# A change to a kernel

A Trainium2 kernel in Tile for eight cores. Each change is traced through the code before it is run; then its result is given, and at the end why.

## The inputs

From the reference program:

~~~python
kernel_name = 'mk_adj_preln_d1_adj_r2_a94aad'
_drawn_inputs = setup_float32
def setup_float32(seed: int=0):
    np.random.seed(seed)
    _w = jnp.asarray
    def _rec_inputs():
        import jax
        import jax.numpy as jnp
        _gk = jax.random.key(0)
        x = 7.22e-05 + 1 * jax.random.normal(jax.random.fold_in(_gk, 1), (8, 1024, 512), jnp.float32)
        _a = jax.random.bernoulli(jax.random.fold_in(_gk, 2), 0.015625, (8, 1024, 1024))
        _a = jnp.logical_or(_a, jnp.swapaxes(_a, -1, -2))
        _a = jnp.logical_or(_a, jnp.eye(1024, dtype=bool))
        _af = _a.astype(jnp.float32)
        _af = _af * jax.random.uniform(jax.random.fold_in(_gk, 3), (8, 1024, 1024), jnp.float32, 0.05, 4.42607)
        adj = _af
        return (x, adj)
    x, adj = _rec_inputs()
    def _L0_gnn_setup():
        import jax, jax.numpy as jnp
        import numpy as np
        NUM_HEADS = 16
        key = jax.random.key(0)
        ks = jax.random.split(key, 7)
        B, N, D = (16, 256, 512)
        return {'x': jax.random.normal(ks[0], (B, N, D), dtype=jnp.float32), 'spatial_encoding': jax.random.normal(ks[1], (B, N, N), dtype=jnp.float32), 'edge_encoding': jax.random.normal(ks[2], (B, N, N), dtype=jnp.float32), 'Wq': jax.random.normal(ks[3], (D, D), dtype=jnp.float32) * D ** (-0.5), 'Wk': jax.random.normal(ks[4], (D, D), dtype=jnp.float32) * D ** (-0.5), 'Wv': jax.random.normal(ks[5], (D, D), dtype=jnp.float32) * D ** (-0.5), 'Wo': jax.random.normal(ks[6], (D, D), dtype=jnp.float32) * D ** (-0.5)}
    _L0_gnn_all = _L0_gnn_setup()
    _L0_gnn_in = {k: v for k, v in _L0_gnn_all.items() if k in ('Wq', 'Wk', 'Wv', 'Wo')}
    del _L0_gnn_all
    return {'x': x, 'adj': adj, 'L0_gnn_Wq': _L0_gnn_in['Wq'], 'L0_gnn_Wk': _L0_gnn_in['Wk'], 'L0_gnn_Wv': _L0_gnn_in['Wv'], 'L0_gnn_Wo': _L0_gnn_in['Wo']}
def setup_float32(seed=0):
    import zlib
    import numpy as np
    out = dict(_drawn_inputs(seed))
    spreads = {}
    factors = {'L0_gnn_Wq': 3.331, 'L0_gnn_Wk': 3.282}
    for name, (base, spread) in spreads.items():
        noise = np.random.default_rng([zlib.crc32(name.encode()), seed]).standard_normal(out[name].shape)
        drawn = base * np.exp(spread * noise) if base else spread * noise
        out[name] = jnp.asarray(drawn.astype(out[name].dtype))
    for name, factor in factors.items():
        out[name] = (out[name] * factor).astype(out[name].dtype)
    return out
def setup_inputs():
    return {k: jnp.asarray(v).astype(jnp.bfloat16) for k, v in setup_float32(0).items()}
~~~

## The kernel

This version passes the check below.

~~~python
from concourse import mybir
import concourse.bass as bass
import concourse.masks as masks
BF = mybir.dt.bfloat16
F32 = mybir.dt.float32
ACTF = mybir.ActivationFunctionType
ALU = mybir.AluOpType
ET_ = mybir.EngineType
N, D, H, HD = 1024, 512, 16, 32
NT = N // 128
KT = D // 128
HG = 4
CH = 256
NCH = N // CH
SCALE = D ** -0.5
EPS = 1e-5
LAG = 5
FIRST_AV = 10
TAIL = 12
ADJ_AT = (16, 20, 24, 28, 32, 36, 40, 44)
ADJ_MAX, REC_MIN, REC_MAX = 16.0, 1e-30, 1e13
OPEN_AT = 50
def input_shard_spec():
    ax = ("core_a", "core_b", "hbm")
    return {"x": (ax, None, None), "adj": (ax, None, None)}
def kernel(tc, ins, outs):
    nc = tc.nc
    x, adj = ins["x"], ins["adj"]
    out = outs[0]
    with (
        tc.sbuf_pool(name="const", bufs=1) as cp,
        tc.psum_pool(name="ps_s", bufs=2) as ps_s,
        tc.psum_pool(name="ps_a", bufs=1) as ps_a,
        tc.psum_pool(name="ps_m", bufs=1) as ps_m,
    ):
        xs = cp.tile([128, NT, D], BF, name="xs")
        xr = x[0].rearrange("(t p) d -> p t d", p=128)
        wall = cp.tile([128, 4, KT, D], BF, name="wall")
        wraw = {nm: wall[:, i] for i, nm in enumerate(("Wk", "Wq", "Wv", "Wo"))}
        wr = {nm: ins["L0_gnn_" + nm][:, :].rearrange("(t p) d -> p t d", p=128) for nm in wraw}
        adjs = cp.tile([128, NT, N], BF, name="adjs")
        ar = adj[0].rearrange("(t p) m -> p t m", p=128)
        for i in range(2):
            nc.sync.dma_start(out=xs[:, 2 * i:2 * i + 2, :], in_=xr[:, 2 * i:2 * i + 2, :])
        for nm in ("Wk", "Wq"):
            nc.sync.dma_start(out=wraw[nm][:, 0, :], in_=wr[nm][:, 0, :])
        nc.sync.dma_start(out=xs[:, 4:8, :], in_=xr[:, 4:8, :])
        nc.sync.dma_start(out=wraw["Wv"], in_=wr["Wv"])
        nc.sync.dma_start(out=adjs[:, 0:2, :], in_=ar[:, 0:2, :])
        nc.sync.dma_start(out=adjs[:, 2:4, :], in_=ar[:, 2:4, :])
        for nm in ("Wk", "Wq"):
            nc.sync.dma_start(out=wraw[nm][:, 1:4, :], in_=wr[nm][:, 1:4, :])
        for c in (2, 3):
            nc.sync.dma_start(out=adjs[:, 2 * c:2 * c + 2, :], in_=ar[:, 2 * c:2 * c + 2, :])
        nc.sync.dma_start(out=wraw["Wo"], in_=wr["Wo"])
        warm = cp.tile([128, 512], BF, name="warm")
        nc.gpsimd.memset(warm[:], 0.0)
        ident = cp.tile([128, 128], BF, name="ident")
        masks.make_identity(nc, ident[:])
        Vx = [cp.tile([128, H, HD + 1], BF, name=f"V{t}") for t in range(NT)]
        for t in range(NT):
            nc.gpsimd.memset(Vx[t][:, :, HD:HD + 1], 1.0)
        hT = [[cp.tile([128, 2, 512], BF, name=f"hT{h}{k}") for k in range(2)] for h in range(2)]
        hn = [cp.tile([128, D], BF, name=f"hn{t}") for t in range(NT)]
        wkq = [cp.tile([128, 2, KT, 128], BF, name=f"wkq{g}") for g in range(HG)]
        wT = {nm: cp.tile([128, KT, D], BF, name="T" + nm) for nm in ("Wv", "Wo")}
        qT = [cp.tile([128, N], BF, name=f"qT{g}") for g in range(HG)]
        kT = [cp.tile([128, N], BF, name=f"kT{g}") for g in range(HG)]
        ET = [cp.tile([128, NT, CH], BF, name=f"ET{c}") for c in range(NCH)]
        recs = cp.tile([128, NT, H], F32, name="recs")
        good = cp.tile([128, NT * H + NT], BF, name="good")
        ones = cp.tile([128, 16], BF, name="ones")
        nc.gpsimd.memset(ones[:], 1.0)
        flag_all = cp.tile([1, 8, 16], F32, name="flag_all")
        flag_i = cp.tile([1, 1], mybir.dt.int32, name="flag_i")
        with (
            tc.sbuf_pool(name="work", bufs=2) as wp,
            tc.sbuf_pool(name="pp", bufs=12) as pp,
            tc.manual_schedule(engines={ET_.PE, ET_.Activation, ET_.DVE, ET_.Pool, ET_.SP}),
        ):
            def dummy(n, pool=None, name="misc"):
                p = (pool or ps_m).tile([128, 512], F32, name=name)
                for i in range(n):
                    nc.tensor.matmul(p[:], warm[:, 0:128], warm[:], start=True, stop=True, skip_group_check=True)
            sts = [cp.tile([128, 4, 6], F32, name=f"st{hf}") for hf in range(2)]
            def bn(t):
                nc.vector.bn_stats(sts[t // 4][:, t % 4, :], xs[:, t, :])
            def ln_stats(hf):
                ts = range(hf * 4, hf * 4 + 4)
                st = sts[hf]
                mv = wp.tile([128, 4, 2], F32, name="mv")
                for j, t in enumerate(ts):
                    nc.vector.bn_aggr(mv[:, j, :], st[:, j, :])
                ve = wp.tile([128, 4], F32, name="ve")
                nc.vector.tensor_scalar(ve[:], mv[:, :, 1], EPS, None, op0=ALU.add)
                sd = wp.tile([128, 4], F32, name="sd")
                nc.scalar.activation(sd[:], ve[:], ACTF.Sqrt)
                rs = wp.tile([128, 4], F32, name="rs")
                nc.vector.reciprocal(rs[:], sd[:])
                return mv, rs
            def ln_norm(hf, mv, rs, on_act, on_pool):
                nb = wp.tile([128, 4], F32, name="nb")
                nc.vector.scalar_tensor_tensor(nb[:], mv[:, :, 0], -1.0, rs[:], op0=ALU.mult, op1=ALU.mult)
                for j in range(4):
                    t = hf * 4 + j
                    if j in on_act:
                        nc.scalar.activation(hn[t][:], xs[:, t, :], ACTF.Identity, bias=nb[:, j:j + 1],
                                             scale=rs[:, j:j + 1])
                    else:
                        eng = nc.gpsimd if j in on_pool else nc.vector
                        eng.tensor_scalar(hn[t][:], xs[:, t, :], rs[:, j:j + 1], nb[:, j:j + 1],
                                          op0=ALU.mult, op1=ALU.add)
            def trans_h(hf, evac1):
                ps = [ps_m.tile([128, 2, 512], BF, name="misc"), ps_a.tile([128, 2, 512], BF, name="po")]
                for j in range(4):
                    for kt in range(KT):
                        nc.tensor.transpose(ps[kt // 2][:, kt % 2, j * 128:(j + 1) * 128],
                                            hn[hf * 4 + j][:, kt * 128:(kt + 1) * 128], ident[:])
                nc.vector.tensor_scalar(hT[hf][0][:], ps[0][:], 0.0, None, op0=ALU.max)
                evac1(hT[hf][1][:], ps[1][:])
            def relu_act(o, i):
                nc.scalar.activation(o, i, ACTF.Relu)
            def relu_dve(o, i):
                nc.vector.tensor_scalar(o, i, 0.0, None, op0=ALU.max)
            bank = {"pool": (ps_m, "misc")}
            done = {(0, 0, 0), (1, 0, 0)}
            def bank_tile(shape, dt):
                pool, name = bank["pool"]
                return pool.tile(shape, dt, name=name)
            def job_kq(g, copy=nc.vector.tensor_copy):
                p = {}
                def step(i):
                    if i == 0:
                        p[0] = bank_tile([128, 2, KT, 128], BF)
                    nm = ("Wk", "Wq")[i]
                    for kt in range(KT):
                        nc.tensor.transpose(p[0][:, i, kt, :], wraw[nm][:, g, kt * 128:(kt + 1) * 128], ident[:])
                    if i == 1:
                        copy(wkq[g][:], p[0][:])
                return [lambda i=i: step(i) for i in range(2)]
            def job_trans(nm, kh, copy=nc.vector.tensor_copy):
                p = {}
                def step(k2):
                    if k2 == 0:
                        p[0] = bank_tile([128, 2, 512], BF)
                    kt = kh * 2 + k2
                    for ot in range(KT):
                        nc.tensor.transpose(p[0][:, k2, ot * 128:(ot + 1) * 128],
                                            wraw[nm][:, ot, kt * 128:(kt + 1) * 128], ident[:])
                    if k2 == 1:
                        copy(wT[nm][:, kh * 2:kh * 2 + 2, :], p[0][:])
                return [lambda i=i: step(i) for i in range(2)]
            def job_proj(which, g, hf):
                p = {}
                dst = (kT, qT)[which]
                def step(kt):
                    if kt == 0:
                        p[0] = bank_tile([128, 512], F32)
                    nc.tensor.matmul(p[0][:], wkq[g][:, which, kt, :], hT[hf][kt // 2][:, kt % 2, :],
                                     start=kt == 0, stop=kt == KT - 1)
                    if kt == KT - 1:
                        nc.vector.tensor_copy(dst[g][:, hf * 512:(hf + 1) * 512], p[0][:])
                        done.add((which, g, hf))
                return [lambda i=i: step(i) for i in range(KT)]
            def job_v(t):
                p = {}
                def step(kt):
                    if kt == 0:
                        p[0] = bank_tile([128, H, HD], F32)
                    nc.tensor.matmul(p[0][:], hT[t // 4][kt // 2][:, kt % 2, (t % 4) * 128:(t % 4 + 1) * 128],
                                     wT["Wv"][:, kt, :], start=kt == 0, stop=kt == KT - 1)
                    if kt == KT - 1:
                        nc.vector.tensor_copy(Vx[t][:, :, 0:HD], p[0][:])
                        done.add(("v", t))
                return [lambda i=i: step(i) for i in range(KT)]
            def make_E(c):
                p = ps_s.tile([128, NT, CH], BF, name="s")
                for mt in range(NT):
                    for j in range(2):
                        nc.tensor.transpose(p[:, mt, j * 128:(j + 1) * 128],
                                            adjs[:, 2 * c + j, mt * 128:(mt + 1) * 128], ident[:])
                nc.scalar.activation(ET[c][:], p[:], ACTF.Exp, scale=2.0)
            def run(job):
                for s in job:
                    s()
            bank["pool"] = (ps_s, "s")
            dummy(8)
            for t in range(4):
                bn(t)
            mv0, rs0 = ln_stats(0)
            run(job_kq(0, copy=nc.scalar.copy))
            ln_norm(0, mv0, rs0, (2,), (3,))
            bn(4)
            bn(5)
            dummy(3, ps_s, "s")
            trans_h(0, relu_act)
            run(job_trans("Wv", 0, nc.scalar.copy))
            bn(6)
            bn(7)
            pk = ps_m.tile([128, 512], F32, name="misc")
            pq = ps_a.tile([128, 512], F32, name="po")
            for w, p in ((0, pk), (1, pq)):
                for kt in range(KT):
                    nc.tensor.matmul(p[:], wkq[0][:, w, kt, :], hT[0][kt // 2][:, kt % 2, :],
                                     start=kt == 0, stop=kt == KT - 1)
            mv1, rs1 = ln_stats(1)
            nc.scalar.copy(qT[0][:, 0:512], pq[:])
            nc.vector.tensor_copy(kT[0][:, 0:512], pk[:])
            ln_norm(1, mv1, rs1, (), (3,))
            BLK = [(0, 256), (256, 256), (512, 256), (768, 256), (768, 128), (896, 128)]
            phases = ([(c, 0) for c in range(NCH)] + [(c, g) for g in range(1, HG) for c in (0, 1)]
                      + [(c, g) for c in (2, 4, 5) for g in range(1, HG)])
            tiles = [(c, g, tp, h) for c, g in phases for tp in range(NT * BLK[c][1] // 512) for h in range(4)]
            units = [tiles[i:i + 3] for i in range(0, len(tiles), 3)]
            NU = len(units)
            fill = []
            fill.append([2, job_proj(0, 0, 1)])
            fill += [[4, job_trans("Wv", 1)]]
            for t, d in zip(range(NT), (8, 9, 9, 10, 11, 12, 12, 13)):
                fill.append([d, job_v(t)])
                if t == 4:
                    fill.append([10, job_proj(1, 0, 1)])
            for g in range(1, HG):
                d = 20 + 10 * (g - 1)
                fill += [[d, job_kq(g)], [d, job_proj(0, g, 0)], [d, job_proj(1, g, 0)], [d, job_proj(0, g, 1)]]
            fill += [[46, job_trans("Wo", 0)], [46, job_trans("Wo", 1)]]
            for g in range(1, HG):
                fill.append([47 + 5 * g, job_proj(1, g, 1)])
            E_AT = {1: 0, 5: 1, 10: 2, 15: 3}
            state = {"P": {}, "po": None, "oT": {}, "frac": 0.0}
            def geom(c, tp):
                n0, w = BLK[c]
                nk = 512 // w
                return n0, w, [tp * nk + k for k in range(nk)]
            def do_S(u):
                needed = {k for c, g, tp, h in units[u] for m in geom(c, tp)[2]
                          for k in ((0, g, m // 4), (1, g, BLK[c][0] // 512))}
                while not needed <= done:
                    one_step(u, True)
                ps = ps_s.tile([128, 3, 512], F32, name="s")
                n = len(units[u])
                for k in range(4):
                    for j, (c, g, tp, h) in enumerate(units[u]):
                        n0, w, mts = geom(c, tp)
                        if k >= len(mts):
                            continue
                        mt = mts[k]
                        nc.tensor.matmul(ps[:, j, k * w:(k + 1) * w],
                                         kT[g][h * 32:(h + 1) * 32, mt * 128:(mt + 1) * 128],
                                         qT[g][h * 32:(h + 1) * 32, n0:n0 + w],
                                         start=k == 0, stop=k == len(mts) - 1, skip_group_check=True)
                P = pp.tile([128, 3, 512], BF, name="P")
                nc.scalar.activation(P[:, 0:n], ps[:, 0:n], ACTF.Exp, scale=SCALE)
                state["P"][u] = P
            def do_mult(u):
                P = state["P"][u]
                eng = nc.gpsimd if (u % 4 == 3 and u < NU - TAIL) else nc.vector
                j = 0
                while j < len(units[u]):
                    c, g, tp, h = units[u][j]
                    e = j
                    while e < len(units[u]) and units[u][e][:3] == (c, g, tp):
                        e += 1
                    n0, w, mts = geom(c, tp)
                    eb = ET[n0 // CH][:, mts[0]:mts[-1] + 1, n0 % CH:n0 % CH + w]
                    Pv = P[:, j:e].rearrange("p j (k n) -> p j k n", n=w)
                    if e - j > 1:
                        eng.tensor_tensor(Pv, Pv, eb.unsqueeze(1).to_broadcast([128, e - j, len(mts), w]),
                                          op=ALU.mult)
                    else:
                        eng.tensor_tensor(Pv[:, 0], Pv[:, 0], eb, op=ALU.mult)
                    j = e
            av = [(u, j) for u in range(NU) for j in range(len(units[u]))]
            def do_AV(it):
                left = 4
                while av and left and max(av[0][0] + (LAG if av[0][0] < NU - TAIL else 2), FIRST_AV) <= it:
                    u, j = av[0]
                    c, g, tp, h = units[u][j]
                    n0, w, mts = geom(c, tp)
                    if not {("v", m) for m in mts} <= done:
                        break
                    av.pop(0)
                    left -= 1
                    P = state["P"][u]
                    if tp == 0 and h == 0:
                        state["po"] = ps_a.tile([128, w // 128, 4, HD + 1], F32, name="po")
                    po = state["po"]
                    for k, mt in enumerate(mts):
                        for nt in range(w // 128):
                            nc.tensor.matmul(po[:, nt, h, :], P[:, j, k * w + nt * 128:k * w + nt * 128 + 128],
                                             Vx[mt][:, g * 4 + h, :],
                                             start=(mt == 0 and h == 0 and nt == 0),
                                             stop=(mt == NT - 1 and h == 3 and nt == w // 128 - 1),
                                             skip_group_check=True)
                    if mts[-1] == NT - 1 and h == 3:
                        end_phase(c, g)
                        break
            def end_phase(c, g):
                print("DBG end", c, g, state["it"], "fill", len(fill), [(j[0], len(j[1])) for j in fill[:6]])
                po = state["po"]
                ntn = BLK[c][1] // 128
                t0 = BLK[c][0] // 128
                rec = recs[:, t0:t0 + ntn, g * 4:g * 4 + 4]
                nc.vector.reciprocal(rec, po[:, :, :, HD])
                on = wp.tile([128, ntn, 4, HD], BF, name=f"on{ntn}")
                nc.vector.tensor_tensor(on[:], po[:, :, :, 0:HD],
                                        rec.unsqueeze(3).to_broadcast([128, ntn, 4, HD]), op=ALU.mult)
                add_job(1, 1, [lambda: phase_T(c, g, on)])
            later = []
            def add_job(wait, slack, job):
                later.append((state["it"] + wait, [state["it"] + wait + slack, job]))
            def release(it, force=False):
                for item in list(later):
                    if item[0] <= it or force:
                        later.remove(item)
                        at = 1 if fill and len(fill[0]) == 3 else 0
                        while at < len(fill) and fill[at][0] <= item[1][0]:
                            at += 1
                        fill.insert(at, item[1])
            oTt = [cp.tile([128, HG, 128], BF, name=f"oT{t}") for t in range(NT)]
            def phase_T(c, g, on):
                n0, w = BLK[c]
                ntn = w // 128
                p = bank_tile([128, ntn, 128], BF)
                for nt in range(ntn):
                    nc.tensor.transpose(p[:, nt, :], on[:, nt].rearrange("p h d -> p (h d)"), ident[:])
                for nt in range(ntn):
                    nc.vector.tensor_copy(oTt[n0 // 128 + nt][:, g, :], p[:, nt, :])
                if g == HG - 1 and c < len(BLK) - 1:
                    y = wp.tile([128, ntn, D], BF, name=f"y{ntn}")
                    for nt in range(ntn):
                        add_job(1, 2 + nt, job_out(c, nt, ntn, y))
            def job_out(c, nt, ntn, y):
                p = {}
                t = BLK[c][0] // 128 + nt
                def step(g):
                    if g == 0:
                        p[0] = bank_tile([128, 512], F32)
                    nc.tensor.matmul(p[0][:], oTt[t][:, g, :], wT["Wo"][:, g, :], start=g == 0, stop=g == HG - 1)
                    if g == HG - 1:
                        nc.vector.tensor_tensor(y[:, nt, :], p[0][:], xs[:, t, :], op=ALU.add)
                        if nt == ntn - 1:
                            sends.append((state["it"] + 1, c, y))
                return [lambda i=i: step(i) for i in range(HG)]
            def last_out(gs):
                t = NT - 1
                if gs[0] == 0:
                    state["fin"] = ps_s.tile([128, 512], F32, name="s")
                    nc.tensor.matmul(state["fin"][:], ident[:], xs[:, t, :], start=True, stop=False)
                for g in gs:
                    nc.tensor.matmul(state["fin"][:], oTt[t][:, g, :], wT["Wo"][:, g, :], start=False,
                                     stop=g == HG - 1)
                if gs[-1] == HG - 1:
                    y = wp.tile([128, 1, D], BF, name="y1")
                    nc.scalar.copy(y[:, 0, :], state["fin"][:])
                    exchange(len(BLK) - 1, y)
            sends = []
            land2 = cp.tile([128, 8, 2, D], BF, name="land2")
            adjv = adjs[:].rearrange("p t (h d) -> p t h d", h=2)
            wallv = wall[:].rearrange("p w (a t) d -> p (w a) t d", t=2)
            wallo = wall[:].rearrange("p w (a t) d -> p (w a) t d", t=1)
            slots_of = {0: adjv, 1: wallv, 2: land2[:], 4: wallo[:, 0:8], 5: wallo[:, 8:16]}
            outs_of = {0: adjs[:], 1: wall[:], 2: land2[:], 4: wall[:, 0:2], 5: wall[:, 2:4]}
            sem_of = {0: 0, 1: 1, 2: 2, 4: 0, 5: 1}
            state["cc"] = None
            def adj_step(i):
                u16 = mybir.dt.uint16
                f = land2[:].rearrange("p r t d -> p (r t d)").rearrange("p (t m) -> p t m", t=NT)
                if i < 4:
                    b = f[:, 2 * i:2 * i + 2, :]
                    nc.vector.tensor_scalar(b.bitcast(u16), adjs[:, 2 * i:2 * i + 2, :].bitcast(u16), 0x7FFF, None,
                                            op0=ALU.bitwise_and)
                    nc.vector.tensor_tensor(b[:, :, 0:512], b[:, :, 0:512], b[:, :, 512:1024], op=ALU.max)
                elif i < 6:
                    b = f[:, 4 * (i - 4):4 * (i - 4) + 4, :]
                    nc.vector.tensor_tensor(b[:, :, 0:256], b[:, :, 0:256], b[:, :, 256:512], op=ALU.max)
                elif i == 6:
                    for w in (128, 64):
                        nc.vector.tensor_tensor(f[:, :, 0:w], f[:, :, 0:w], f[:, :, w:2 * w], op=ALU.max)
                else:
                    am = wp.tile([128, NT], F32, name="am")
                    nc.vector.tensor_reduce(am[:], f[:, :, 0:64], axis=mybir.AxisListType.X, op=ALU.max)
                    le = wp.tile([128, NT], F32, name="le")
                    nc.vector.tensor_scalar(le[:], am[:], ADJ_MAX, None, op0=ALU.is_le)
                    nc.vector.scalar_tensor_tensor(good[:, NT * H:], am[:], 0.0, le[:], op0=ALU.is_gt, op1=ALU.mult)
            def flag():
                rf = recs[:].rearrange("p t h -> p (t h)")
                le = wp.tile([128, NT * H], F32, name="rle")
                nc.vector.tensor_scalar(le[:], rf, REC_MAX, None, op0=ALU.is_le)
                nc.vector.scalar_tensor_tensor(good[:, 0:NT * H], rf, REC_MIN, le[:], op0=ALU.is_ge, op1=ALU.mult)
                gm = wp.tile([128, 1], BF, name="gm")
                nc.vector.tensor_reduce(gm[:], good[:], axis=mybir.AxisListType.X, op=ALU.min)
                p = ps_m.tile([1, 16], F32, name="misc")
                nc.tensor.matmul(p[:], gm[:], ones[:], start=True, stop=True)
                mine = wp.tile([1, 16], F32, name="flag")
                nc.vector.tensor_scalar(mine[:], p[:], 127.5, None, op0=ALU.is_lt)
                cc = state["h"]
                inc = cc.remote_dma_broadcast_einops(flag_all[:], mine[:], remote_sem=cc.sems[2],
                                                     repeat="R p f -> S p R f")
                cc.wait_inc(cc.sems[2], inc, acquire=[flag_all[:]])
                nc.vector.tensor_reduce(flag_i[:], flag_all[:, :, 0], axis=mybir.AxisListType.X, op=ALU.max)
            def open_cc(blocks):
                if state["cc"]:
                    state["cc"].__exit__(None, None, None)
                state["cc"] = tc.collective(replica_groups=[list(range(8))],
                                            shared_outs=[outs_of[c] for c in blocks] + [flag_all[:]] * (len(blocks) == 2),
                                            sems=3)
                state["h"] = state["cc"].__enter__()
            def exchange(c, y):
                print("DBG exch", c, state["it"], NU)
                n0, w = BLK[c]
                cc = state["h"]
                recv = cc.sems[sem_of[c]]
                slots = slots_of[c]
                inc = cc.remote_dma_broadcast_einops(slots, y[:], remote_sem=recv, repeat="R p t d -> S p R t d")
                cc.wait_inc(recv, inc, acquire=[outs_of[c]])
                for r in range(8):
                    nc.sync.dma_start(out=out[r, n0:n0 + w].rearrange("(t p) d -> p t d", p=128), in_=slots[:, r])
                if c == 2:
                    open_cc((4, 5))
            banks = [(ps_m, "misc"), (ps_a, "po")]
            ended = {"misc": -1, "po": -1}
            def pick_bank(it):
                for b in banks[:2 if it < FIRST_AV - 1 else 1]:
                    if ended[b[1]] < it:
                        return b
                return None
            def one_step(it, force=False):
                job = fill[0]
                if len(job) == 2:
                    b = pick_bank(it) or (banks[0] if force else None)
                    if b is None:
                        return False
                    bank["pool"] = b
                    job.append(b[1])
                s = job[1].pop(0)
                if not job[1]:
                    fill.pop(0)
                    ended[job[2]] = it
                s()
                return True
            def run_fill(it):
                need, total = 0.0, 0
                for job in fill:
                    total += len(job[1])
                    need = max(need, total / max(1, job[0] - it))
                state["frac"] = min(state["frac"] + need, 4 if it < 12 else 2 if need < 2.3 else 3)
                while state["frac"] >= 1 and fill:
                    if not one_step(it):
                        break
                    state["frac"] -= 1
                if not fill:
                    state["frac"] = 0.0
            it = 0
            while it < NU or av or fill or later:
                state["it"] = it
                if it < NU:
                    do_S(it)
                if it == 1:
                    trans_h(1, relu_dve)
                if it in E_AT:
                    make_E(E_AT[it])
                do_AV(it)
                if it == NU:
                    last_out([0, 1])
                if it == OPEN_AT:
                    open_cc((0, 1, 2))
                if 0 < it <= NU:
                    release(it)
                    run_fill(it)
                elif it:
                    release(it, True)
                    while fill:
                        one_step(it, True)
                        release(it, True)
                for item in list(sends):
                    if item[0] <= it or it >= NU:
                        sends.remove(item)
                        exchange(*item[1:])
                if 0 < it <= NU:
                    do_mult(it - 1)
                if it in ADJ_AT:
                    adj_step(ADJ_AT.index(it))
                it += 1
            last_out([2, 3])
            flag()
            state["cc"].__exit__(None, None, None)
        fl = nc.values_load(flag_i[0:1, 0:1], min_val=0, max_val=1)
        with tc.If(fl != 0):
            exact(tc, x, ar, out, xs, qT, kT, Vx, wT["Wo"], ident, adjs, ps_s, ps_a, ps_m)
def exact(tc, x, ar, out, xs, qT, kT, Vx, woT, ident, land, ps_s, ps_a, ps_m):
    nc = tc.nc
    AX = mybir.AxisListType.X
    with tc.sbuf_pool(name="slow", bufs=2) as sp, tc.sbuf_pool(name="slow1", bufs=1) as sp1:
        y = sp1.tile([128, NT, D], BF, name="y")
        for t in range(NT):
            a2 = sp.tile([128, N], BF, name="a2")
            nc.sync.dma_start(out=a2[:], in_=ar[:, t, :])
            nc.vector.tensor_scalar(a2[:], a2[:], 2.0, None, op0=ALU.mult)
            on = sp.tile([128, H, HD], BF, name="on")
            for h in range(H):
                g, r = h // 4, (h % 4) * 32
                s = ps_s.tile([128, 2, 512], F32, name="s")
                for j in range(2):
                    nc.tensor.matmul(s[:, j], qT[g][r:r + 32, t * 128:(t + 1) * 128],
                                     kT[g][r:r + 32, j * 512:(j + 1) * 512], start=True, stop=True)
                a = sp.tile([128, N], F32, name="a")
                nc.vector.scalar_tensor_tensor(a[:], s[:].rearrange("p j n -> p (j n)"), SCALE, a2[:],
                                               op0=ALU.mult, op1=ALU.add)
                st = sp.tile([128, 6], F32, name="st")
                nc.vector.tensor_reduce(st[:, 0:1], a[:], axis=AX, op=ALU.max)
                nc.vector.tensor_reduce(st[:, 1:2], a[:], axis=AX, op=ALU.min)
                nc.vector.scalar_tensor_tensor(st[:, 2:3], st[:, 1:2], -1.0, st[:, 0:1], op0=ALU.mult, op1=ALU.max)
                nc.vector.tensor_scalar(st[:, 3:4], st[:, 0:1], -1.0, None, op0=ALU.mult)
                P = sp.tile([128, N], BF, name="P")
                nc.scalar.activation(P[:], a[:], ACTF.Exp, bias=st[:, 3:4], accum_out=st[:, 4:5])
                nc.vector.reciprocal(st[:, 5:6], st[:, 4:5])
                nc.vector.scalar_tensor_tensor(st[:, 5:6], st[:, 2:3], 0.0, st[:, 5:6], op0=ALU.is_gt, op1=ALU.mult)
                pt = ps_m.tile([128, NT, 128], BF, name="misc")
                for mt in range(NT):
                    nc.tensor.transpose(pt[:, mt, :], P[:, mt * 128:(mt + 1) * 128], ident[:])
                PT = sp.tile([128, NT, 128], BF, name="PT")
                nc.vector.tensor_copy(PT[:], pt[:])
                o = ps_a.tile([128, HD], F32, name="po")
                for mt in range(NT):
                    nc.tensor.matmul(o[:], PT[:, mt, :], Vx[mt][:, h, 0:HD], start=mt == 0, stop=mt == NT - 1)
                nc.vector.tensor_scalar(on[:, h, :], o[:], st[:, 5:6], None, op0=ALU.mult)
            ot = ps_m.tile([128, HG, 128], BF, name="misc")
            for g in range(HG):
                nc.tensor.transpose(ot[:, g, :], on[:, 4 * g:4 * g + 4, :].rearrange("p h d -> p (h d)"), ident[:])
            oT = sp.tile([128, HG, 128], BF, name="oT")
            nc.vector.tensor_copy(oT[:], ot[:])
            w = ps_a.tile([128, D], F32, name="po")
            for g in range(HG):
                nc.tensor.matmul(w[:], oT[:, g, :], woT[:, g, :], start=g == 0, stop=g == HG - 1)
            nc.vector.tensor_tensor(y[:, t, :], w[:], xs[:, t, :], op=ALU.add)
        slots = land[:].rearrange("p t (h d) -> p t h d", h=2)
        for c in range(NCH):
            with tc.collective(replica_groups=[list(range(8))], shared_outs=[land[:]], sems=1) as cc:
                inc = cc.remote_dma_broadcast_einops(slots, y[:, 2 * c:2 * c + 2, :], remote_sem=cc.sems[0],
                                                     repeat="R p t d -> S p R t d")
                cc.wait_inc(cc.sems[0], inc, acquire=[land[:]])
            for r in range(8):
                nc.sync.dma_start(out=out[r, c * CH:(c + 1) * CH].rearrange("(t p) d -> p t d", p=128),
                                  in_=slots[:, r])
~~~

## The check

Each version is built for the chip and then run in the instruction-level simulator with its race detector on. The run must end, and the outputs must be finite and agree with the reference within bounds. A version can fail by a data race, a semaphore race, a deadlock, NaN or inf, wrong values, a read of memory that it has not written, or a refusal by the build. The simulator fills memory that was never written with NaN and refuses most reads of bytes that still belong to an earlier tile. Tile gives a tile its slot at its first write; tiles of one tag take their slots in the order in which the code first writes them, while other ready work may be reordered; a deadlock over slots is found when the kernel is built.

## Change 1, to the kernel above

~~~diff
--- before.py
+++ after.py
@@ -15,11 +15,12 @@
 SCALE = D ** -0.5
 EPS = 1e-5
 LAG = 5
-FIRST_AV = 10
+FIRST_AV = 7
 TAIL = 12
+SLACK = 0.35
 ADJ_AT = (16, 20, 24, 28, 32, 36, 40, 44)
 ADJ_MAX, REC_MIN, REC_MAX = 16.0, 1e-30, 1e13
-OPEN_AT = 50
+OPEN_AT = 44
 def input_shard_spec():
     ax = ("core_a", "core_b", "hbm")
     return {"x": (ax, None, None), "adj": (ax, None, None)}
@@ -57,9 +58,10 @@
         nc.gpsimd.memset(warm[:], 0.0)
         ident = cp.tile([128, 128], BF, name="ident")
         masks.make_identity(nc, ident[:])
-        Vx = [cp.tile([128, H, HD + 1], BF, name=f"V{t}") for t in range(NT)]
-        for t in range(NT):
-            nc.gpsimd.memset(Vx[t][:, :, HD:HD + 1], 1.0)
+        Vx = [[cp.tile([128, 4, 4, HD + 1], BF, name=f"V{g}{q}") for q in range(2)] for g in range(HG)]
+        for g in range(HG):
+            for q in range(2):
+                nc.gpsimd.memset(Vx[g][q][:, :, :, HD:HD + 1], 1.0)
         hT = [[cp.tile([128, 2, 512], BF, name=f"hT{h}{k}") for k in range(2)] for h in range(2)]
         hn = [cp.tile([128, D], BF, name=f"hn{t}") for t in range(NT)]
         wkq = [cp.tile([128, 2, KT, 128], BF, name=f"wkq{g}") for g in range(HG)]
@@ -75,7 +77,7 @@
         flag_i = cp.tile([1, 1], mybir.dt.int32, name="flag_i")
         with (
             tc.sbuf_pool(name="work", bufs=2) as wp,
-            tc.sbuf_pool(name="pp", bufs=12) as pp,
+            tc.sbuf_pool(name="pp", bufs=9) as pp,
             tc.manual_schedule(engines={ET_.PE, ET_.Activation, ET_.DVE, ET_.Pool, ET_.SP}),
         ):
             def dummy(n, pool=None, name="misc"):
@@ -149,6 +151,7 @@
                                             wraw[nm][:, ot, kt * 128:(kt + 1) * 128], ident[:])
                     if k2 == 1:
                         copy(wT[nm][:, kh * 2:kh * 2 + 2, :], p[0][:])
+                        done.add((nm, kh))
                 return [lambda i=i: step(i) for i in range(2)]
             def job_proj(which, g, hf):
                 p = {}
@@ -162,17 +165,20 @@
                         nc.vector.tensor_copy(dst[g][:, hf * 512:(hf + 1) * 512], p[0][:])
                         done.add((which, g, hf))
                 return [lambda i=i: step(i) for i in range(KT)]
-            def job_v(t):
+            def job_v(g, q):
                 p = {}
-                def step(kt):
-                    if kt == 0:
-                        p[0] = bank_tile([128, H, HD], F32)
-                    nc.tensor.matmul(p[0][:], hT[t // 4][kt // 2][:, kt % 2, (t % 4) * 128:(t % 4 + 1) * 128],
-                                     wT["Wv"][:, kt, :], start=kt == 0, stop=kt == KT - 1)
-                    if kt == KT - 1:
-                        nc.vector.tensor_copy(Vx[t][:, :, 0:HD], p[0][:])
-                        done.add(("v", t))
-                return [lambda i=i: step(i) for i in range(KT)]
+                def step(j):
+                    if j == 0:
+                        p[0] = bank_tile([128, 4, 4, HD], F32)
+                    for kt in range(KT):
+                        nc.tensor.matmul(p[0][:, j], hT[q][kt // 2][:, kt % 2, j * 128:(j + 1) * 128],
+                                         wT["Wv"][:, kt, g * 128:(g + 1) * 128],
+                                         start=j == 0 and kt == 0, stop=j == 3 and kt == KT - 1,
+                                         skip_group_check=True)
+                    if j == 3:
+                        nc.vector.tensor_copy(Vx[g][q][:, :, :, 0:HD], p[0][:])
+                        done.add(("v", g, q))
+                return [lambda i=i: step(i) for i in range(4)]
             def make_E(c):
                 p = ps_s.tile([128, NT, CH], BF, name="s")
                 for mt in range(NT):
@@ -208,26 +214,21 @@
             nc.vector.tensor_copy(kT[0][:, 0:512], pk[:])
             ln_norm(1, mv1, rs1, (), (3,))
             BLK = [(0, 256), (256, 256), (512, 256), (768, 256), (768, 128), (896, 128)]
-            phases = ([(c, 0) for c in range(NCH)] + [(c, g) for g in range(1, HG) for c in (0, 1)]
-                      + [(c, g) for c in (2, 4, 5) for g in range(1, HG)])
+            phases = ([(c, 0) for c in (0, 1, 2, 3)]
+                      + [(0, 1), (1, 1), (0, 2), (1, 2), (0, 3), (2, 1), (1, 3), (2, 2), (2, 3)]
+                      + [(c, g) for c in (4, 5) for g in range(1, HG)])
             tiles = [(c, g, tp, h) for c, g in phases for tp in range(NT * BLK[c][1] // 512) for h in range(4)]
             units = [tiles[i:i + 3] for i in range(0, len(tiles), 3)]
             NU = len(units)
-            fill = []
-            fill.append([2, job_proj(0, 0, 1)])
-            fill += [[4, job_trans("Wv", 1)]]
-            for t, d in zip(range(NT), (8, 9, 9, 10, 11, 12, 12, 13)):
-                fill.append([d, job_v(t)])
-                if t == 4:
-                    fill.append([10, job_proj(1, 0, 1)])
-            for g in range(1, HG):
-                d = 20 + 10 * (g - 1)
-                fill += [[d, job_kq(g)], [d, job_proj(0, g, 0)], [d, job_proj(1, g, 0)], [d, job_proj(0, g, 1)]]
-            fill += [[46, job_trans("Wo", 0)], [46, job_trans("Wo", 1)]]
-            for g in range(1, HG):
-                fill.append([47 + 5 * g, job_proj(1, g, 1)])
+            fill = [[2, job_proj(0, 0, 1)], [5, job_trans("Wv", 1)], [6, job_v(0, 0)], [8, job_v(0, 1)],
+                    [10, job_proj(1, 0, 1)]]
+            for g, d in ((1, 20), (2, 31), (3, 41)):
+                fill += [[d, job_kq(g)], [d, job_proj(0, g, 0)], [d, job_proj(1, g, 0)], [d, job_proj(0, g, 1)],
+                         [d + 4, job_v(g, 0)], [d + 5, job_v(g, 1)]]
+            fill += [[47, job_proj(1, 1, 1)], [48, job_trans("Wo", 0)], [48, job_trans("Wo", 1)]]
+            fill += [[57, job_proj(1, 2, 1)], [63, job_proj(1, 3, 1)]]
             E_AT = {1: 0, 5: 1, 10: 2, 15: 3}
-            state = {"P": {}, "po": None, "oT": {}, "frac": 0.0}
+            state = {"P": {}, "po": None, "oT": {}, "lag": 0.0, "nav": 0}
             def geom(c, tp):
                 n0, w = BLK[c]
                 nk = 512 // w
@@ -273,14 +274,16 @@
             av = [(u, j) for u in range(NU) for j in range(len(units[u]))]
             def do_AV(it):
                 left = 4
+                state["nav"] = 0
                 while av and left and max(av[0][0] + (LAG if av[0][0] < NU - TAIL else 2), FIRST_AV) <= it:
                     u, j = av[0]
                     c, g, tp, h = units[u][j]
                     n0, w, mts = geom(c, tp)
-                    if not {("v", m) for m in mts} <= done:
+                    if not {("v", g, m // 4) for m in mts} <= done:
                         break
                     av.pop(0)
                     left -= 1
+                    state["nav"] += 1
                     P = state["P"][u]
                     if tp == 0 and h == 0:
                         state["po"] = ps_a.tile([128, w // 128, 4, HD + 1], F32, name="po")
@@ -288,7 +291,7 @@
                     for k, mt in enumerate(mts):
                         for nt in range(w // 128):
                             nc.tensor.matmul(po[:, nt, h, :], P[:, j, k * w + nt * 128:k * w + nt * 128 + 128],
-                                             Vx[mt][:, g * 4 + h, :],
+                                             Vx[g][mt // 4][:, mt % 4, h, :],
                                              start=(mt == 0 and h == 0 and nt == 0),
                                              stop=(mt == NT - 1 and h == 3 and nt == w // 128 - 1),
                                              skip_group_check=True)
@@ -440,17 +443,13 @@
                 s()
                 return True
             def run_fill(it):
-                need, total = 0.0, 0
-                for job in fill:
-                    total += len(job[1])
-                    need = max(need, total / max(1, job[0] - it))
-                state["frac"] = min(state["frac"] + need, 4 if it < 12 else 2 if need < 2.3 else 3)
-                while state["frac"] >= 1 and fill:
+                budget = 1.33 + (1.76 if it in E_AT else 0.0)
+                used = state["lag"] + 0.38 + 0.2 * state["nav"] + (0.9 if it in E_AT else 0.0)
+                while fill and used + 0.22 <= budget + SLACK:
                     if not one_step(it):
                         break
-                    state["frac"] -= 1
-                if not fill:
-                    state["frac"] = 0.0
+                    used += 0.22
+                state["lag"] = max(0.0, used - budget)
             it = 0
             while it < NU or av or fill or later:
                 state["it"] = it
@@ -463,7 +462,7 @@
                 do_AV(it)
                 if it == NU:
                     last_out([0, 1])
-                if it == OPEN_AT:
+                if it >= OPEN_AT and not state["cc"] and {("Wo", 0), ("Wo", 1)} <= done:
                     open_cc((0, 1, 2))
                 if 0 < it <= NU:
                     release(it)
@@ -523,7 +522,7 @@
                 nc.vector.tensor_copy(PT[:], pt[:])
                 o = ps_a.tile([128, HD], F32, name="po")
                 for mt in range(NT):
-                    nc.tensor.matmul(o[:], PT[:, mt, :], Vx[mt][:, h, 0:HD], start=mt == 0, stop=mt == NT - 1)
+                    nc.tensor.matmul(o[:], PT[:, mt, :], Vx[h // 4][mt // 4][:, mt % 4, h % 4, 0:HD], start=mt == 0, stop=mt == NT - 1)
                 nc.vector.tensor_scalar(on[:, h, :], o[:], st[:, 5:6], None, op0=ALU.mult)
             ot = ps_m.tile([128, HG, 128], BF, name="misc")
             for g in range(HG):
~~~

### Trace

1. Hunks in order.
   - Constants: FIRST_AV 10→7, new SLACK, OPEN_AT 50→44.
   - Vx becomes `[g][q]` tiles `[128,4,4,33]`, with ones column by Pool memset.
   - `pp` bufs 12→9.
   - `job_trans` adds `(nm, kh)` to `done`.
   - `job_v(g, q)`: one 2 KiB bank, 16 matmuls in four steps.
   - Phase order, `fill` list and `state` keys change.
   - `do_AV`: gate `("v", g, m // 4)`, counter `nav`, new Vx index.
   - `run_fill`: a time budget replaces deadline pressure.
   - `open_cc` waits for both Wo jobs.
   - `exact`: new Vx index.

2. V operands. `job_v` accumulates four column ranges of one bank, with `start=j == 0 and kt == 0`. Per the Trainium skill's PSUM page, that start clears the bank's bits, and each later range's first matmul finds clear bits and overwrites. Groups use disjoint columns, so the sums are right. The copy fills columns 0:32 and the memset column 32. `Vx[g][mt // 4][:, mt % 4, h, :]` is key tile mt, head 4g+h; `exact` uses the same map. Closed.

3. Unit counts. Thirteen phases of 16 tiles and six of 8 give 256 tiles and NU=86. ET[1], ET[2], ET[3] are made at 5, 10, 15; their first mults come at 6, 11 and 17. Closed.

4. Early fill, normal limit 1.33+0.35=1.68, step 0.22. it=1: proj(0,0,1) on misc, Wv1 on po. it=2: v(0,0), one step of v(0,1). it=3: v(0,1) ends, two of proj(1,0,1). it=4: that ends, kq(1) on po. it=5: proj(0,1,0) on misc, proj(1,1,0) on po, both end. it=6 uses misc only. Does a po job straddle the first AV at it=7? No: po ended at 5.

5. P slots at 9. Unit u is safe if AV of unit u-9 is issued by u-1, so 3(t-7) tiles by the end of iteration t are enough. AV does 4, 8, 12, 16, 20, 24 at t=7..12 and then follows 3(t-4), apart from breaks at phase ends. V(1) ends at 14 (needed near 26), V(2) at 30 (needed near 37), V(3) at 46 (needed at 48). The gate never stalls; three units of room remain.

6. Does `open_cc` at 44 offer land2 before `adj_step(7)` reads it? V(3,1) runs 44–46, proj(1,1,1) is finished by the forced step at 48, Wo jobs run at 49 and 50. So it opens at 51, after every read of adjs, land2 and wall as weights. The first exchange is at 59. Closed.

7. Middle fill: job_out(0,·) runs 55–58, phase_T(2,1) 59, proj(1,3,1) 60–62 (before S at 64), phase_T(1,3) 64, job_out(1,·) 65–69, phase_T(2,2) 70. `fill` is empty from 71 to 74, so `lag` is 0 there. AV stands at 207 tiles after 73 and at 208 after 74, ending (2,3).

8. The tail, where phases have 8 tiles and LAG becomes 2 for units from 74.
   - 75: nav 4 (212). phase_T(2,3) runs; used 1.40, lag .07.
   - 76: nav 4 (216), (4,1) ends and writes `on1`. Used 1.25; one step of job_out(2,0), since 1.69 > 1.68. Lag .14.
   - 77: units ≤72 allowed, nav 3 (219). Two steps, lag .23. phase_T(4,1), deadline 78, goes in ahead of job_out(2,1), deadline 79.
   - 78: nav 4 (223). One step ends job_out(2,0). Lag .30.
   - 79: nav 1 (224), (4,2) ends, second `on1`. phase_T(4,1) runs; the bank rule stops the next job. Lag 0.
   - 80: nav 4 (228). phase_T(4,2), deadline 81, queues behind job_out(2,1). Two steps of that job, used 1.62, lag .29.
   - 81: nav 4 (232), (4,3) ends, third `on1`; it reuses (4,1)'s slot, freed by 79's transpose. Used 1.47, and 1.69 > 1.68: no step. Lag .14.
   - 82: nav 4 (236). One step (third of four), lag .21.
   - 83: nav 4 (240), (5,1) ends: fourth `on1`.

9. Is the slot free at 83? `on = wp.tile([128, ntn, 4, HD], BF, name=f"on{ntn}")` comes from `wp` with `bufs=2`. The fourth tile needs (4,2)'s slot. That tile's last reader is phase_T(4,2)'s `nc.tensor.transpose(p[:, nt, :], on[:, nt]...)`, not yet written in program order. DVE therefore waits for PE at this multiply.

10. Can PE still reach that transpose? In 83 `run_fill` starts at .21+1.18=1.39 and does one step: job_out(2,1)'s last matmul. Its `y` add on DVE is behind the stalled multiply. phase_T(4,2) cannot start in 83, because `ended["misc"]` is 83. In 84, `do_AV` comes before `run_fill`. It opens a new `po` for (5,2) with `ps_a` bufs=1. That needs the stalled multiply to finish reading (5,1)'s `po`. PE, kept in written order by `manual_schedule`, stops there, before the transpose. The misc bank gives a second cycle: phase_T(4,2) also needs the bank that job_out(2,1)'s blocked add must release.

11. Does any forced step break it? `do_S(80..85)` needs only kT and qT halves already done, the last at 62. Forced draining begins at it=86, too late. Float rounding does not matter: the closest comparisons from 75 to 83 miss by 0.01, and `lag` restarts from 0 at 74 and 79.

12. Weighing: PSUM accumulation, P slots, po hand-over and the collective's opening all hold. The fixed schedule gives a certain cycle: DVE multiply for (5,1) → PE transpose of (4,2)'s `on1` → PE AV of (5,2) → the `po` held by that multiply. The forecast is a deadlock over slots, likely found at build.

Verdict before the run: it deadlocks (chance of passing: 8 in 100).

### Result

The version deadlocked.

~~~text
concourse.bass_interp.DeadlockException: Deadlock detected!
Tile on1_2825 (needed by I-2826, InstTensorTensor from kernel.py::309) is waiting for a slot of tag 'on1' (without tag= or offset=, a tile's tag is its name) of pool 'work' (bufs=2); all of that tag's slots are held by on1_2680, on1_2755.
Tile po_2846 (needed by I-2847, InstMatmult from kernel.py::293) is waiting for a slot of tag 'po' (without tag= or offset=, a tile's tag is its name) of pool 'ps_a' (bufs=1); all of that tag's slots are held by po_2773.
If the tiles on a line above must be live at the same time, raise bufs= for their tag or give some of them another tag.
Core 0, ins I-2828, InstTensorTensor from kernel.py::344 deadlocked waiting for instruction I-2826, InstTensorTensor from kernel.py::309 to start in instruction I-2828
Core 0, ins I-2829, InstTensorTensor from kernel.py::269 deadlocked waiting for instruction I-2828, InstTensorTensor from kernel.py::344 to start in instruction I-2829
Core 0, ins I-2830, InstTensorTensor from kernel.py::272 deadlocked waiting for instruction I-2829, InstTensorTensor from kernel.py::269 to start in instruction I-2830
Core 0, ins I-2848, InstMatmult from kernel.py::293 deadlocked waiting for instruction I-2847, InstMatmult from kernel.py::293 to start in instruction I-2848
Core 0, ins I-2849, InstMatmult from kernel.py::293 deadlocked waiting for instruction I-2848, InstMatmult from kernel.py::293 to start in instruction I-2849
Core 0, ins I-2853, InstMatmult from kernel.py::293 deadlocked waiting for instruction I-2850, Ins
~~~

## Trying a fix

Steps 9 and 10 hold: `on1_2825` is (5,1)'s tile, `on1_2680` and `on1_2755` are earlier holders, `po_2846` is (5,2)'s. Block 5 needs its own tag. Late transposes also put `last_out([0, 1])` before phase_T(5,1), so 86 must drain first; as coded, draining starts at 87.

~~~diff
--- before.py
+++ after.py
@@ -306,5 +306,5 @@
                 rec = recs[:, t0:t0 + ntn, g * 4:g * 4 + 4]
                 nc.vector.reciprocal(rec, po[:, :, :, HD])
-                on = wp.tile([128, ntn, 4, HD], BF, name=f"on{ntn}")
+                on = wp.tile([128, ntn, 4, HD], BF, name=f"on{ntn}{c // 5}")
                 nc.vector.tensor_tensor(on[:], po[:, :, :, 0:HD],
                                         rec.unsqueeze(3).to_broadcast([128, ntn, 4, HD]), op=ALU.mult)
@@ -461,9 +461,7 @@
                     make_E(E_AT[it])
                 do_AV(it)
-                if it == NU:
-                    last_out([0, 1])
                 if it >= OPEN_AT and not state["cc"] and {("Wo", 0), ("Wo", 1)} <= done:
                     open_cc((0, 1, 2))
-                if 0 < it <= NU:
+                if 0 < it < NU:
                     release(it)
                     run_fill(it)
@@ -473,4 +471,6 @@
                         one_step(it, True)
                         release(it, True)
+                    if it == NU:
+                        last_out([0, 1])
                 for item in list(sends):
                     if item[0] <= it or it >= NU:
~~~

Block 5's `on` tiles at 83 and 85 get fresh slots; the third, at 87, follows the drain that now runs at 86 and transposes (5,1). `last_out([0, 1])` comes after that drain, so `oT7` group 1 is written before it is read, a fault the deadlock hid. A budget tie at 84 matters neither way. The new tag costs 512 bytes per partition. The main risk is an unseen ordering fault in the exchanges. Chance of passing: 84 in 100.

The patched version passed the check.

The run confirms that the version now builds and passes the check; nothing ran on a chip. The patch cures the slot cycle for the check. It gives up 512 bytes per partition and the early place of `last_out([0, 1])`. "86 must drain first" is too strong: `last_out([2, 3])` after the loop shows a later place. "Block 5 needs its own tag" is too strong as well: the build message also names a larger `bufs=` for the tag, and four slots would hold the four `on1` tiles written up to 83. That was not run. The last two hunks are not proven alone. `on10`, block 4's two-slot tag, keeps the dependence on late transposes.

## Why change 1 failed

The deciding rule is that the last reads of a two-slot tag's two live tiles must not both be queued behind an instruction that waits, directly or through other engines, for the third tile's slot. It comes from `bufs=2` and the written order of `manual_schedule`. Before the change, `need = max(need, total / max(1, job[0] - it))` raised the step rate for due jobs.

The second fault, by recount only, follows another rule: a read must be written after the write it needs, and `last_out([0, 1])` has no gate on phase_T(5,1).

On a chip. The build stops while the instructions are being ordered, so no program exists and nothing reaches a chip.

The trace in hindsight. Steps 8 to 10 decided it. Recounting 75 to 83 gives the same steps and lags, with 1.69 over 1.68 at 76 and 81. Step 5's "three units of room remain" is too much at a phase break: after iteration 15, 32 tiles are consumed against the 24 of that step's bound, two whole units; the slots still suffice. Step 11's "Forced draining begins at it=86" is one early: `if 0 < it <= NU` with NU=86 still takes `run_fill` at 86, so forcing begins at 87, and its conclusion of too late stands. The trace also left out that `last_out([0, 1])` at 86 comes before phase_T(5,1) in written order. The 51 and 59 of step 6 do not appear in the output shown; the patched version passed with the fill schedule before 86 left as it was.

To carry over. When a change replaces deadline-driven filler with a time budget under a manual schedule, trace the tail, where phases are shortest. Check that each transpose freeing a two-slot tile is written before any instruction on its own engine that waits for the second later phase end, if that phase end's tile has the same tag and so reuses the slot, and that code placed at a fixed iteration still comes after the filler jobs whose results it reads.
